# A change to a kernel

A Trainium2 kernel in Tile for eight cores. Each change is traced through the code before it is run; then its result is given, and at the end why.

## The inputs

From the reference program:

~~~python
kernel_name = 'mk_hybrid_d1_jaxref_r4_1b2991'
~~~

The reference program's inputs, by name, type and shape, before any split over the cores:

~~~text
L0_attn_a_x: bfloat16 [2, 1024, 1024]
L0_attn_a_w_attn: bfloat16 [3072, 1024]
L0_attn_a_w_proj: bfloat16 [1024, 1024]
L0_attn_a_adapter_wte: bfloat16 [10, 1024]
L0_attn_a_gating: bfloat16 [1]
L0_attn_b_Wqk_w: bfloat16 [256, 1024]
L0_attn_b_Wqk_b: bfloat16 [256]
L0_attn_b_Wv_w: bfloat16 [128, 1024]
L0_attn_b_Wv_b: bfloat16 [128]
L0_attn_b_Wo_w: bfloat16 [1024, 128]
L0_attn_b_Wo_b: bfloat16 [1024]
L0_ffn_W_base: bfloat16 [1024, 1024]
L0_ffn_b_base: bfloat16 [1024]
L0_ffn_W_router: bfloat16 [8, 1024]
L0_ffn_b_router: bfloat16 [8]
L0_ffn_lora_A: bfloat16 [8, 1024, 16]
L0_ffn_lora_B: bfloat16 [8, 16, 1024]
~~~

## The kernel

This version passes the check below. Parts that the changes do not touch are left out, as marked.

~~~python
import numpy as np
from concourse import bass, mybir
from concourse.kernels.custom_comms.operand import DstId, remote_transfer
from concourse.libnrt import (
    PhysicalAddress,
    get_dma_mask_from_physical,
    logical_to_physical_core_id,
)
F32, BF, F16 = mybir.dt.float32, mybir.dt.bfloat16, mybir.dt.float16
AF = mybir.ActivationFunctionType
ALU = mybir.AluOpType
AX = mybir.AxisListType.X
POOL = mybir.EngineType.Pool
ARMS = 256
THRESH = 115200.0
ALL = [list(range(8))]
def input_shard_spec():
    return {"L0_attn_a_x": ("core_a", None, None)}
def _phys(arm, rank):
    lg = arm.logical % 128
    return logical_to_physical_core_id(
        lg - lg % 8 + rank, arm.node_id_4 & 1, trn_type="TRN2"
    )
def _mask(src, dst, taken, want):
    free = get_dma_mask_from_physical(src, dst) & ~taken
    mine = [e for e in range(16) if free >> e & 1][:want]
    assert len(mine) == want, (src, dst, hex(free))
    return sum(1 << e for e in mine)
def _send(dst_phys, engines, sem, src, dst):
    pa = PhysicalAddress.from_phys(dst_phys)
    return remote_transfer(
        dst_ids=[DstId(rid=pa.rid, pnc=pa.pnc)],
        dma_engine_mask=engines,
        remote_sem=sem,
        src=src,
        dst=dst,
    )
def _consts():
    ident = np.eye(128, dtype=np.float32)
# ... lines 40 to 47 left out
    blk = (np.arange(128)[:, None] // 32 == np.arange(128)[None, :] // 32)
# ... lines 49 to 51 left out
    inv = np.tile(1.0 / np.arange(1, 9, dtype=np.float32), (128, 1))
    c32 = np.concatenate([ident, np.ones((128, 128), np.float32), inv], 1)
    return c16.astype(np.float16), c32.astype(np.float32)
def kernel(tc, ins, outs):
    nc = tc.nc
    I = {k.replace("L0_", ""): v for k, v in ins.items()}
# ... lines 58 to 61 left out
    mm = nc.tensor.matmul
    V, S, G, P = nc.vector, nc.scalar, nc.gpsimd, nc.tensor
# ... lines 64 to 67 left out
    with ExitStack() as es:
        sb = es.enter_context(tc.sbuf_pool(name="sb", bufs=1))
        psum = {}
        def open_psum(name, nx=8):
            psum["nx"] = nx
            if "es" in psum:
                psum["es"].close()
            psum["es"] = ExitStack()
            psum["pool"] = psum["es"].enter_context(tc.psum_pool(name=name, bufs=1, reuse_waits="tile"))
        open_psum("psa")
        es.callback(lambda: psum["es"].close())
        es1 = ExitStack()
        s1 = es1.enter_context(tc.sbuf_pool(name="s1", bufs=1))
        wk = es1.enter_context(tc.sbuf_pool(name="wk1", bufs=2))
        def T(shape, dt, name):
            return sb.tile(shape, dt, name=name)
        def T1(shape, dt, name):
            return s1.tile(shape, dt, name=name)
        def W(shape, dt, tag, bufs=2):
            return wk.tile(shape, dt, name=tag, tag=tag, bufs=bufs)
        def PA(shape=(128, 512), dt=F32):
            return psum["pool"].tile(list(shape), dt, name="A", tag="A", bufs=2)
        def PB(shape=(128, 512), dt=F32):
            return psum["pool"].tile(list(shape), dt, name="B", tag="B", bufs=2)
        def PX(shape=(128, 512), dt=F32):
            return psum["pool"].tile(list(shape), dt, name="X", tag="X", bufs=psum["nx"])
        def PS():
            return psum["pool"].tile([128, 1024], F32, name="S", tag="S", bufs=2)
        c16 = T([128, 512], F16, "c16s")
        cs16 = T1([128, 2048], F16, "cs16")
        c32 = T([128, c32n.shape[1]], F32, "c32s")
        ident, rot = c16[:, 0:128], c16[:, 128:256]
        blk, onesr16 = c16[:, 256:384], c16[:, 384:512]
        cos, sin = cs16[:, 0:1024], cs16[:, 1024:2048]
        ident32, ones32, invk = c32[:, 0:128], c32[:, 128:256], c32[:, 256:264]
        hTa = T1([128, 8, 1024], F16, "hTa")
        waT = T1([128, 8, 768], BF, "waT")
        wan = s1.tile([128, 3, 2, 1024], BF, name="wan", tag="wan")
        xnn = [sb.tile([128, 4, 1024], BF, name=f"xn{h}", tag=f"xn{h}") for h in range(2)]
# ... lines 107 to 109 left out
        SY = nc.sync
        def load_x(t):
            SY.dma_start(out=xn[t], in_=xt_src[t * 128:(t + 1) * 128, :])
        def load_w(s):
            SY.dma_start(out=wan[:, s], in_=wa[s, bass.ds(grp * 256, 256), :].rearrange("(t p) c -> p t c", p=128))
# ... lines 115 to 128 left out
        nc.sync.dma_start(out=wte[:], in_=I["attn_a_adapter_wte"][:, :])
        nc.sync.dma_start(out=wr[:], in_=I["ffn_W_router"][:, :])
        gat = T([128, 1], BF, "gat")
        nc.sync.dma_start(out=c32[:], in_=c32d[:, :])
        nc.sync.dma_start(out=gat[:], in_=I["attn_a_gating"][:].rearrange("(o n) -> o n", o=1).to_broadcast([128, 1]))
        wpT = sb.tile([128, 8, 1024], BF, name="wpT", tag="wpf")
        sb0 = sb
        wbT = T([128, 8, 1024], BF, "wbT")
        wqkr = T([128, 8, 256], BF, "wqkr")
        wvr = T([128, 8, 128], BF, "wvr")
        nc.sync.dma_start_transpose(out=wqkr[:], in_=I["attn_b_Wqk_w"][:, :])
        nc.sync.dma_start_transpose(out=wvr[:], in_=I["attn_b_Wv_w"][:, :])
        woN = T([128, 8, 128], BF, "woN")
        nc.sync.dma_start(out=woN[:], in_=I["attn_b_Wo_w"].rearrange("(t p) c -> p t c", p=128))
        bqk = T([1, 256], BF, "bqk")
        nc.sync.dma_start(out=bqk[:], in_=I["attn_b_Wqk_b"].rearrange("(o n) -> o n", o=1))
        bv = T([1, 128], BF, "bv")
        nc.sync.dma_start(out=bv[:], in_=I["attn_b_Wv_b"].rearrange("(o n) -> o n", o=1))
        nc.sync.dma_start_transpose(out=wpT[:], in_=I["attn_a_w_proj"][:, :])
        nc.sync.dma_start_transpose(out=wbT[:], in_=I["ffn_W_base"][:, :])
        xo = T([128, 2, 1024], BF, "xo")
        nc.sync.dma_start(
            out=xo[:], in_=x[0, bass.ds(grp * 256, 256), :].rearrange("(t p) c -> p t c", p=128)
        )
        lA = T([128, 8, 8, 16], BF, "lA")
        for c in range(8):
            nc.sync.dma_start(
                out=lA[:, c], in_=I["ffn_lora_A"][:, c * 128:(c + 1) * 128, :].rearrange("e p r -> p e r")
            )
        lB = T([128, 1024], BF, "lB")
        nc.sync.dma_start(out=lB[:], in_=I["ffn_lora_B"].rearrange("e r o -> (e r) o"))
        bb = T([128, 1024], BF, "bb")
        nc.sync.dma_start(out=bb[:], in_=I["ffn_b_base"].rearrange("(o n) -> o n", o=1).to_broadcast([128, 1024]))
        wob = T([128, 1024], BF, "wob")
        nc.sync.dma_start(out=wob[:], in_=I["attn_b_Wo_b"].rearrange("(o n) -> o n", o=1).to_broadcast([128, 1024]))
        brt = T([128, 8], BF, "brt")
        nc.sync.dma_start(out=brt[:], in_=I["ffn_b_router"].rearrange("(o n) -> o n", o=1).to_broadcast([128, 8]))
        identb = T([128, 128], BF, "identb")
        V.tensor_copy(identb[:], ident)
        id256 = T([128, 128], BF, "id256")
        V.tensor_scalar(id256[:], ident, 1.0 / 256.0, None, ALU.mult)
        onesrow = T([128, 128], BF, "onesrow")
        V.tensor_copy(onesrow[:], onesr16)
        oneb = T([128, 128], BF, "oneb")
        V.memset(oneb[:], 1.0)
        blk4 = T1([128, 32], BF, "blk4")
        V.tensor_copy(blk4[:], blk[:, 0:128:4])
        one1 = T([1, 256], BF, "one1")
        V.memset(one1[:], 1.0)
        eps = T([128, 1], F32, "eps")
        V.memset(eps[:], 1e-5)
        def rsqrt_eps(dst, var):
            S.activation(dst, var, AF.Ln, bias=eps[:])
            S.activation(dst, dst, AF.Exp, scale=-0.5)
        def bn(src, dst):
            st = W([128, 2, 6], F32, "bnst", 4)
            V.bn_stats(st[:, 0, :], src[:, 0:512])
            V.bn_stats(st[:, 1, :], src[:, 512:1024])
            V.bn_aggr(dst, st[:].rearrange("p a b -> p (a b)"))
        hhs, rss, mvs = {}, {}, {}
        def xstat(*ts):
            sts = []
            for n, t in enumerate(ts):
                st = W([128, 2, 6], F32, "bnst", 4)
                sts.append(st)
                mvs[t] = W([128, 2], F32, "mv1", 4)
                V.bn_stats(st[:, 0, :], xn[t][:, 0:512])
                if n:
                    xrstd(ts[n - 1], sts[n - 1])
                V.bn_stats(st[:, 1, :], xn[t][:, 512:1024])
            return lambda: xrstd(ts[-1], sts[-1])
        def xrstd(t, st):
            V.bn_aggr(mvs[t][:], st[:].rearrange("p a b -> p (a b)"))
            rss[t] = W([128, 1], F32, "rs1", 4)
            rsqrt_eps(rss[t][:], mvs[t][:, 1:2])
        def xnorm(t):
            hhs[t] = W([128, 1024], F16, "hh", 2)
            V.tensor_scalar(hhs[t][:], xn[t], mvs[t][:, 0:1], rss[t][:], ALU.subtract, ALU.mult)
        def xtr(t, evac, alloc):
            p = alloc((128, 1024), F16)
            for c in range(8):
                P.transpose(p[:, c * 128:(c + 1) * 128], hhs[t][:, c * 128:(c + 1) * 128], ident)
            evac(hTa[:, :, t * 128:(t + 1) * 128], p[:].rearrange("p (c n) -> p c n", c=8))
        def wtile(s, t, evac):
            p = (PA if s == 2 else PB)((128, 1024), BF)
            for c in range(8):
                P.transpose(p[:, c * 128:(c + 1) * 128], wan[:, s, t, c * 128:(c + 1) * 128], identb[:])
            col = s * 256 + t * 128
            evac(waT[:, :, col:col + 128], p[:].rearrange("p (c n) -> p c n", c=8))
# ... lines 218 to 221 left out
        def qk_mm(h, which, i, half):
            col = which * 256 + i * 128
            cs = slice(512 * h, 512 * h + 512)
            key = (h, which, i)
            if half == 0:
                qkp[key] = PB()
            p = qkp[key]
            for c in range(4 * half, 4 * half + 4):
                mm(p[:], waT[:, c, col:col + 128], hTa[:, c, cs], start=(c == 0), stop=(c == 7))
            if half == 1:
                qkb[key] = W([128, 512], F16, "qb")
                (S.copy, V.tensor_copy)[h](qkb[key][:], p[:])
        def qk_rot(h, which, i):
            cs = slice(512 * h, 512 * h + 512)
            p, qb = qkp[h, which, i], qkb[h, which, i]
            mm(p[:], rot, qb[:], start=True, stop=True)
            t1 = W([128, 512], F16, "t1")
            V.tensor_tensor(t1[:], qb[:], cos[:, cs], ALU.mult)
            t2 = W([128, 512], F16, "t2")
            V.tensor_tensor(t2[:], p[:], sin[:, cs], ALU.mult)
            dst = (qT, kT)[which]
            V.tensor_tensor(dst[:, i, cs], t1[:], t2[:], ALU.add)
        def vproj(t):
            p = PB()
            ts = slice(t * 128, t * 128 + 128)
            for c in range(8):
                mm(p[:, 0:256], hTa[:, c, ts], waT[:, c, 512:768], start=(c == 0), stop=(c == 7))
            V.tensor_copy(vv[:, t, :], p[:, 0:256])
# ... lines 250 to 253 left out
        EN = mybir.EngineType
# ... lines 255 to 286 left out
        def adapter_kv():
            p = PB((128, 1024), BF)
            for c in range(8):
                P.transpose(p[:, c * 16:c * 16 + 10], wte[:, c * 128:(c + 1) * 128], identb[0:10, 0:10])
                P.transpose(p[:, 256 + c * 8:256 + c * 8 + 8], wr[:, c * 128:(c + 1) * 128], identb[0:8, 0:8])
            pv = p[:, 0:128].rearrange("p (c n) -> p c n", c=8)
            for j in range(4):
                V.tensor_copy(wteT[:, :, 32 * j:32 * j + 10], pv[:, :, 0:10])
            V.tensor_copy(wrT[:], p[:, 256:320].rearrange("p (c n) -> p c n", c=8))
        def adapter_k():
            for i in range(2):
                p = PB()
                for c in range(8):
                    mm(p[:, 0:128], waT[:, c, 256 + i * 128:384 + i * 128], wteT[:, c, :], start=(c == 0), stop=(c == 7))
                V.tensor_tensor(akb[:, i, :], p[:, 0:128], blk, ALU.mult)
        def adapter_v():
            p = PB()
            for c in range(8):
                mm(p[:, 0:256], wteT[:, c, :], waT[:, c, 512:768], start=(c == 0), stop=(c == 7))
            for i in range(2):
                V.tensor_tensor(avb[:, i, :], p[:, i * 128:(i + 1) * 128], blk, ALU.mult)
# ... lines 308 to 325 left out
        def adapter2(h):
            pa, ex = ad[h]
            sm = W([128, 32], F32, "asm", 1)
            V.tensor_reduce(sm[:], ex[:], AX, ALU.add)
            rc = W([128, 32], F32, "arc", 1)
            V.reciprocal(rc[:], sm[:])
            rg = W([128, 32], F32, "arg", 1)
            V.tensor_scalar(rg[:], rc[:], gat[:, 0:1], None, ALU.mult)
            V.tensor_tensor(pa[:, :, 0:10], ex[:], rg[:].rearrange("p (g o) -> p g o", o=1).to_broadcast([128, 32, 10]), ALU.mult)
        def adapter3(h):
            pa, ex = ad[h]
            pat = PB((128, 1024), F16)
            for u in range(4):
                for i in range(2):
                    g0 = (u * 2 + i) * 4
                    P.transpose(pat[:, i * 512 + u * 128:i * 512 + (u + 1) * 128],
                                pa[:, g0:g0 + 4, :].rearrange("p g n -> p (g n)"), ident)
            pas = W([128, 1024], F16, "pas", 1)
            V.tensor_copy(pas[:], pat[:])
            ad[h] = pas
        def adapter4(h):
            pas = ad[h]
            for i in range(2):
                p = PB()
                mm(p[:], avb[:, i, :], pas[:, i * 512:(i + 1) * 512], start=True, stop=True)
                V.tensor_copy(ya[:, i, h * 512:(h + 1) * 512], p[:])
        yT = T([128, 4, 2, 256], F16, "yT")
        yA = T([128, 8, 256], F16, "yA")
        kvA = T([128, 4, 1024], F16, "kvA")
        def slow_tiles():
            slow = s1.tile([128, 6144], BF, name="slow", tag="wan")
            mwide, mrow = slow[:, 0:1920], slow[:, 3072:5120].rearrange("p (i q) -> p i q", i=2)
            mt = slow[:, 2048:3072].rearrange("p (t n) -> p t n", t=8)
            G.memset(mwide, 0.0)
            G.affine_select(
                mwide, mwide, pattern=[[-1, 1920]], compare_op=ALU.is_ge, fill=-1e30,
                base=896, channel_multiplier=1,
            )
            G.memset(mt, 0.0)
            return mwide, mt, T1([128, 16, 4], F32, "mxa"), mrow
        def max_pass(i, mwide, mt, mxa, mrow):
            for qt in range(8):
                L = (qt + 1) * 128
# ... lines 369 to 386 left out
        def attn(i, Q, mrow):
            yp, dp = PA(), PA()
            nkb = 4 * Q + 4
            for kb in range(nkb):
# ... lines 391 to 394 left out
                pts = []
                for jj in range(2):
                    s = PS()
                    for j2 in range(2):
                        j = 2 * jj + j2
                        r = slice(32 * j, 32 * j + 32)
                        mm(s[:, j2 * 512:j2 * 512 + w], kT[r, i, ks], qT[r, i, q0:q0 + w], start=True, stop=False)
                        mm(s[:, j2 * 512:j2 * 512 + w], onesrow[r, :], mrow[r, i, q0:q0 + w], start=False, stop=True)
                    pt = W([128, 2, 512], BF, "pt", 7)
                    S.activation(pt[:, :, 0:w], s[:].rearrange("p (j q) -> p j q", j=2)[:, :, 0:w], AF.Exp,
                                 scale=float(32 ** -0.5))
                    if q0 == 128 * kb:
                        G.affine_select(pt[:, :, 0:128], pt[:, :, 0:128], pattern=[[0, 2], [1, 128]],
                                        compare_op=ALU.is_ge, fill=0.0, base=0, channel_multiplier=-1)
                    pts.append(pt)
                for lhs_ones, acc in ((False, yp), (True, dp)):
                    for j in range(4):
                        r = slice(32 * j, 32 * j + 32)
                        l = oneb[:, 0:32] if lhs_ones else vv[:, kb, i * 128 + 32 * j:i * 128 + 32 * j + 32]
                        mm(acc[r, o:512], l, pts[j // 2][:, j % 2, 0:w], start=(kb == 0), stop=(kb == nkb - 1))
            rc = W([128, 512], F32, "rc", 1)
            V.reciprocal(rc[:], dp[:])
            yn = W([128, 512], F32, "ys", 1)
            V.tensor_tensor(yn[:], yp[:], rc[:], ALU.mult)
            cs = slice(512 * Q, 512 * Q + 512)
            G.tensor_tensor(yT[:, 2 * Q:2 * Q + 2, i, :], yn[:].rearrange("p (d q) -> p d q", d=2),
                            ya[:, i, cs].rearrange("p (d q) -> p d q", d=2), ALU.add)
        def attn_fast(i, Q, fill, prev=None):
            nkb = 4 * Q + 4
            acc = []
            todo = []
            def av(kb, pts, o, w):
                for n in range(2):
                    for j in range(4):
                        vc = i * 128 + 32 * j
                        l = oneb[:, 0:32] if n else vv[:, kb, vc:vc + 32]
                        mm(acc[n][32 * j:32 * j + 32, o:512], l, pts[j // 2][:, j % 2, 0:w],
                           start=(kb == 0), stop=(kb == nkb - 1))
            for kb in range(nkb):
                q0 = max(512 * Q, 128 * kb)
                w = 512 * (Q + 1) - q0
                pts = []
                for jj in range(2):
                    s = PS()
                    for j2 in range(2):
                        r = slice(64 * jj + 32 * j2, 64 * jj + 32 * j2 + 32)
                        mm(s[:, j2 * 512:j2 * 512 + w], kT[r, i, kb * 128:kb * 128 + 128], qT[r, i, q0:q0 + w],
                           start=True, stop=True)
                    pt = W([128, 2, 512], BF, "pt", 7)
                    S.activation(pt[:, :, 0:w], s[:].rearrange("p (j q) -> p j q", j=2)[:, :, 0:w], AF.Exp,
                                 scale=float(32 ** -0.5))
                    if q0 == 128 * kb:
                        G.affine_select(pt[:, :, 0:128], pt[:, :, 0:128], pattern=[[0, 2], [1, 128]],
                                        compare_op=ALU.is_ge, fill=0.0, base=0, channel_multiplier=-1)
                    pts.append(pt)
                fill()
                fill()
                if kb == 0:
                    if prev:
                        prev()
                    acc += [PA(), PA()]
                    yp, dp = acc
                todo.append((kb, pts, q0 - 512 * Q, w))
                if len(todo) > 2:
                    av(*todo.pop(0))
# ... lines 460 to 462 left out
            def add_adapter(d=None):
                if d is None:
                    V.tensor_tensor(yv, yv, ya[:, i, 512 * Q:512 * Q + 512].rearrange("p (d q) -> p d q", d=2), ALU.add)
                else:
                    q0 = 512 * Q + 256 * d
                    V.tensor_tensor(yv[:, d], yv[:, d], ya[:, i, q0:q0 + 256], ALU.add)
            def unit_end(final=False):
                rc = W([128, 512], F32, "rc", 1)
                for d in range(2) if final else (None,):
                    qs = slice(0, 512) if d is None else slice(256 * d, 256 * d + 256)
                    S.activation(rc[:, qs], dp[:, qs], AF.Ln)
                    S.activation(rc[:, qs], rc[:, qs], AF.Exp, scale=-1.0)
                    if final:
                        V.tensor_tensor(yv[:, d], yp[:, qs], rc[:, qs], ALU.mult)
                        add_adapter(d)
                    else:
                        V.tensor_tensor(yv, yp[:].rearrange("p (d q) -> p d q", d=2), rc[:].rearrange("p (d q) -> p d q", d=2), ALU.mult)
            return unit_end, add_adapter
        woP = s1.tile([128, 8, 256], BF, name="woP", tag="wan")
        wqk2 = sb.tile([128, 2, 8, 8, 32], BF, name="wqk2", tag="xn0")
        wvo = sb.tile([128, 4096], BF, name="wvo", tag="xn1")
        wq2, wk2 = wqk2[:, 0], wqk2[:, 1]
        wv2 = wvo[:, 0:2048].rearrange("p (c h e) -> p c h e", c=8, h=8)
        woT = wvo[:, 2048:4096].rearrange("p (i o) -> p i o", i=2)
        bias2 = T([1, 3, 8, 32], BF, "bias2")
        def prep_wo():
            G.memset(woP[:], 0.0)
            G.tensor_copy(woP[:].rearrange("p t (h e) -> p t h e", e=32)[:, :, :, 0:16],
                          woN[:].rearrange("p t (h e) -> p t h e", e=16))
        def prep_woT(i):
            p = PB((128, 1024), BF)
            for t in range(8):
                P.transpose(p[:, t * 128:(t + 1) * 128], woP[:, t, i * 128:(i + 1) * 128], identb[:])
            V.tensor_copy(woT[:, i, :], p[:])
        def prep_qk(n):
            raw = wqkr[:].rearrange("p c (h e two) -> p (c h) e two", e=16, two=2)
            w2 = (wq2, wk2)[n]
            G.memset(w2, 0.0)
            G.tensor_copy(w2.rearrange("p c h e -> p (c h) e")[:, :, 0:16], raw[:, :, :, n])
        def prep_v():
            G.memset(wvo[:, 0:2048], 0.0)
            G.tensor_copy(wv2.rearrange("p c h e -> p (c h) e")[:, :, 0:16],
                          wvr[:].rearrange("p c (h e) -> p (c h) e", e=16))
        def prep_b():
            G.memset(bias2[:], 0.0)
            for n in range(2):
                G.tensor_copy(bias2[0:1, n, :, 0:16], bqk[0:1, :].rearrange("p (h e two) -> p h e two", e=16, two=2)[:, :, :, n])
            G.memset(bias2[0:1, 1, :, 16:17], -256.0)
            G.tensor_copy(bias2[0:1, 2, :, 0:16], bv[0:1, :].rearrange("p (h e) -> p h e", e=16))
        nmx = W([128, 2], F32, "nmx", 1)
        okf = T1([1, 1], mybir.dt.int32, "okf")
        sqs = {}
        def norm_sq(h):
            cs = slice(512 * h, 512 * h + 512)
            for n, m in enumerate((qT, kT)):
                sqs[h, n] = W([128, 2, 512], BF, "sq", 2)
                V.tensor_tensor(sqs[h, n][:], m[:, :, cs], m[:, :, cs], ALU.mult)
        def norm_max(h):
            p = PB()
            for n in range(4):
                mm(p[32 * n:32 * n + 32, :], blk4[:], sqs[h, n // 2][:, n % 2, :], start=True, stop=True)
            V.tensor_reduce(nmx[:, h:h + 1], p[:], AX, ALU.max)
        nm1 = W([128, 1], F32, "nm1", 1)
        def bound1():
            V.tensor_tensor(nm1[:], nmx[:, 0:1], nmx[:, 1:2], ALU.max)
        def bound2():
            p = PB()
            mm(p[0:1, 0:128], nm1[:], ident32, start=True, stop=True)
            nr = W([1, 128], F32, "nr", 1)
            V.tensor_copy(nr[:], p[0:1, 0:128])
            npr = W([1, 64], F32, "npr", 1)
            V.tensor_tensor(npr[:], nr[:, 0:64], nr[:, 64:128], ALU.mult)
            nx = W([1, 1], F32, "nx", 1)
            V.tensor_reduce(nx[:], npr[:], AX, ALU.max)
            V.tensor_scalar(okf[:], nx[:], THRESH, None, ALU.is_le)
        L = lambda f, *a: (lambda: f(*a))
        work = []
        def fill():
            if work:
                work.pop(0)()
        def drain():
            while work:
                work.pop(0)()
        evac4 = (V.tensor_copy, PB)
        def seq(*fs):
            return lambda: [f() for f in fs]
        def qkm(*a):
            return seq(L(qk_mm, *a, 0), L(qk_mm, *a, 1))
        def xst(t):
            xstat(t)()
        adds = []
        def unit(i, Q, prev):
            end, add = attn_fast(i, Q, fill, prev)
            adds.append(add)
            drain()
            return end
        work += [seq(L(vproj, 2), L(xst, 4)), seq(L(vproj, 3), L(xnorm, 4)), seq(qkm(0, 1, 1), L(xst, 5)),
                 seq(L(xtr, 4, *evac4), L(xnorm, 5)), seq(qkm(0, 0, 1), L(xst, 6)),
# ... lines 561 to 569 left out
        ec = ExitStack()
        cc = ec.enter_context(tc.collective(replica_groups=ALL, shared_outs=[yA[:], kvA[:]], sems=2, alternate_barrier_sems=True))
        work += [L(prep_b), seq(L(adapter4, 0), L(norm_sq, 1)), L(prep_v), L(adapter1, 1), seq(L(norm_max, 1), L(bound1)), adds[0],
                 L(adapter2, 1), L(bound2), adds[1], L(adapter3, 1), L(prep_woT, 0), L(adapter4, 1), L(prep_woT, 1), adds[2]]
        end = unit(1, 1, end)
        end(True)
        ok = nc.values_load(okf[:], min_val=0, max_val=1)
        with tc.If(ok == 0):
# ... lines 578 to 582 left out
        for arm in tc.SwitchCoreId([POOL], n=ARMS):
            me = arm.logical % 8
            g, ch = me % 4, me - me % 4
            src = _phys(arm, me)
            taken, tr = 0, []
            for d in range(4):
                dst = _phys(arm, ch + d)
                m = _mask(src, dst, taken, 4)
                taken |= m
                tr.append(_send(dst, m, cc.sems[0].sem, yT[:, d], yA[:, 2 * g:2 * g + 2, :]))
            cc.remote_dma_fused(tr)
        cc.wait_inc(cc.sems[0], 16, acquire=[yA[:]])
        es1.close()
        sb = es.enter_context(tc.sbuf_pool(name="s2", bufs=1, reuse_waits="tile"))
        wk = es.enter_context(tc.sbuf_pool(name="wk2", bufs=2, reuse_waits="tile"))
        def half(o):
            return slice(512 * o, 512 * o + 512)
        class Ln:
            def __init__(self, x, t):
                self.x, self.t = x[:, t, :], t
                self.st = W([128, 2, 6], F32, "bnst", 4)
            def stat(self, o):
                V.bn_stats(self.st[:, o, :], self.x[:, half(o)])
            def rstd(self):
                self.m2 = W([128, 2], F32, "m2", 2)
                self.rs = W([128, 1], F32, "rs", 2)
                self.nmr = W([128, 1], F32, "nmr", 2)
                V.bn_aggr(self.m2[:], self.st[:].rearrange("p a b -> p (a b)"))
                rsqrt_eps(self.rs[:], self.m2[:, 1:2])
                V.scalar_tensor_tensor(self.nmr[:], self.m2[:, 0:1], -1.0, self.rs[:], ALU.mult, ALU.mult)
            def norm(self, nv=640):
                self.h = W([128, 1024], F16, "h", 2)
                V.tensor_scalar(self.h[:, 0:nv], self.x[:, 0:nv], self.m2[:, 0:1], self.rs[:], ALU.subtract, ALU.mult)
                if nv < 1024:
                    S.activation(self.h[:, 640:1024], self.x[:, 640:1024], AF.Identity, bias=self.nmr[:], scale=self.rs[:])
            def tr(self, hT):
                ts = slice(self.t * 128, self.t * 128 + 128)
                for o, cp in ((0, V.tensor_copy), (1, S.copy)):
                    p = PX((128, 512), F16)
                    for c in range(4):
                        cc_ = slice((4 * o + c) * 128, (4 * o + c + 1) * 128)
                        P.transpose(p[:, c * 128:(c + 1) * 128], self.h[:, cc_], ident)
                    cp(hT[:, 4 * o:4 * o + 4, ts], p[:].rearrange("p (c n) -> p c n", c=4))
        class Ffn:
            def __init__(self, mmx, resid, xmid, xout):
                self.mmx, self.resid, self.xmid, self.xout = mmx, resid, xmid, xout
                self.hT = W([128, 8, 256], F16, "hT", 2)
                self.ln = [Ln(xmid, t) for t in range(2)]
                self.px, self.m, self.wx, self.hw, self.pb, self.xb = {}, {}, {}, {}, {}, {}
            def x(self, t, o):
                self.px[t, o] = PX()
                self.mmx(t, o, self.px[t, o][:])
            def xev(self, t, o):
                V.tensor_tensor(self.xmid[:, t, half(o)], self.px[t, o][:], self.resid(t, o), ALU.add)
                if o == 1:
                    self.xb[t] = W([128, 1024], F32, "xb", 2)
                    G.tensor_tensor(self.xb[t][:], self.xmid[:, t, :], bb[:], ALU.add)
            def proj(self, t):
                ts = slice(t * 128, t * 128 + 128)
                self.m[t] = m = PX()
                for c in range(8):
                    mm(m[:, 0:8], self.hT[:, c, ts], wrT[:, c, :], start=(c == 0), stop=(c == 7))
                for c in range(8):
                    mm(m[:, 128:256], lA[:, c].rearrange("p e r -> p (e r)"), self.hT[:, c, ts], start=(c == 0), stop=(c == 7))
            def router(self, t):
# ... lines 648 to 658 left out
                V.tensor_scalar(wx[:], z[:].rearrange("p (e o) -> p e o", o=1).to_broadcast([128, 8, 16]), nt[:], 0.0,
                                ALU.add, ALU.max)
            def lora(self, t):
                m = self.m[t]
                mm(m[:, 256:384], self.wx[t][:].rearrange("p e r -> p (e r)"), ident, start=True, stop=True)
                wxT = W([128, 128], F32, "wxT", 2)
                S.copy(wxT[:], m[:, 256:384])
                self.hw[t] = W([128, 128], F16, "hw", 2)
                V.tensor_tensor(self.hw[t][:], m[:, 128:256], wxT[:], ALU.mult)
            def base(self, t, o):
                self.pb[t, o] = PX()
                ts = slice(t * 128, t * 128 + 128)
                for c in range(8):
                    mm(self.pb[t, o][:], self.hT[:, c, ts], wbT[:, c, half(o)], start=(c == 0), stop=False)
            def out(self, t, o):
                mm(self.pb[t, o][:], self.hw[t][:], lB[:, half(o)], start=False, stop=True)
                V.tensor_tensor(self.xout[:, t, half(o)], self.pb[t, o][:], self.xb[t][:, half(o)], ALU.add)
            def front_x(self):
                f, l0 = self, self.ln[0]
                f.x(0, 0)
                f.xev(0, 0)
                f.x(0, 1)
                l0.stat(0)
                f.xev(0, 1)
                l0.stat(1)
            def front_y(self, early=False):
                f, (l0, l1) = self, self.ln
                f.x(1, 0)
                f.xev(1, 0)
                if not early:
                    l0.rstd()
                f.x(1, 1)
                if not early:
                    l0.norm()
                l1.stat(0)
                if not early:
                    l0.tr(f.hT)
                f.xev(1, 1)
                l1.stat(1)
                f.proj(0)
                l1.rstd()
                f.base(0, 0)
                l1.norm()
                f.router(0)
                l1.tr(f.hT)
                f.lora(0)
                f.base(0, 1)
                f.out(0, 0)
        x1 = sb.tile([128, 2, 1024], F32, name="x1", tag="x13")
        x2 = T([128, 2, 1024], F32, "x2")
        def proj_a(t, o, p):
            for c in range(8):
                mm(p, yA[:, c, t * 128:(t + 1) * 128], wpT[:, c, half(o)], start=(c == 0), stop=(c == 7))
        open_psum("psd")
        f = Ffn(proj_a, lambda t, o: xo[:, t, half(o)], x1, x2)
        f.front_x()
        f.front_y()
        n2 = [Ln(x2, t) for t in range(2)]
        x2b = [W([128, 1024], F32, "xb", 2) for _ in range(2)]
        hT = W([128, 8, 256], F16, "hT", 2)
        q2 = T([128, 2, 256], F16, "q2")
        q2m = T([128, 2, 256], F16, "q2m")
        kv = T([128, 1024], F16, "kv")
        pkv = {}
        def qk2(n, w2, t0, nt, dst):
            if n not in pkv:
                pkv[n] = PX()
            p = pkv[n][:].rearrange("p (i q) -> p i q", i=2)
            ts = slice(t0 * 128, (t0 + nt) * 128)
            for i in range(2):
                for c in range(8):
                    mm(p[:, i, ts], w2[:, c, 4 * i:4 * i + 4, :].rearrange("p h e -> p (h e)"), hT[:, c, ts], start=(c == 0), stop=False)
                mm(p[:, i, ts], bias2[0:1, n, 4 * i:4 * i + 4, :].rearrange("p h e -> p (h e)"), one1[0:1, 0:128 * nt],
                   start=False, stop=True)
            S.copy(dst.rearrange("p (i q) -> p i q", i=2)[:, :, ts], p[:, :, ts])
        def v2(t):
            if 2 not in pkv:
                pkv[2] = PX()
            p = pkv[2][:, t * 256:(t + 1) * 256]
            for c in range(8):
                mm(p, hT[:, c, t * 128:(t + 1) * 128], wv2[:, c].rearrange("p h e -> p (h e)"), start=(c == 0), stop=False)
            mm(p, one1[0:1, 0:128], bias2[0:1, 2].rearrange("p h e -> p (h e)"), start=False, stop=True)
            V.tensor_copy(kv[:, 512 + t * 256:512 + (t + 1) * 256], p)
        def add_wob(t):
            G.tensor_tensor(x2b[t][:], x2[:, t, :], wob[:], ALU.add)
        n2[0].stat(0)
        f.proj(1)
        f.out(0, 1)
        f.router(1)
        n2[0].stat(1)
        f.base(1, 0)
        n2[0].rstd()
        n2[0].norm()
        f.lora(1)
        n2[0].tr(hT)
        f.out(1, 0)
        n2[1].stat(0)
        f.base(1, 1)
        f.out(1, 1)
        n2[1].stat(1)
        n2[1].rstd()
        qk2(1, wk2, 0, 1, kv[:, 0:512])
        v2(0)
        n2[1].norm()
        n2[1].tr(hT)
        qk2(1, wk2, 1, 1, kv[:, 0:512])
        v2(1)
        for arm in tc.SwitchCoreId([POOL], n=ARMS):
            me = arm.logical % 8
            g, ch = me % 4, me - me % 4
            src = _phys(arm, me)
            taken, tr = 0, []
            for d in range(4):
                dst = _phys(arm, ch + d)
                m = _mask(src, dst, taken, 4)
                taken |= m
                tr.append(_send(dst, m, cc.sems[1].sem, kv[:, :], kvA[:, g, :]))
            cc.remote_dma_fused(tr)
        for t in range(2):
            add_wob(t)
        qk2(0, wq2, 0, 2, q2[:].rearrange("p i q -> p (i q)"))
        cc.wait_inc(cc.sems[1], 16, acquire=[kvA[:]])
        ec.close()
        fin = [sb0.tile([128, 8, 1024], BF, name="fin0", tag="wpf"), T([128, 8, 1024], BF, "fin1")]
        ov = out.rearrange("b (g t p) c -> t p (b g) c", g=4, p=128)
        cc = es.enter_context(tc.collective(replica_groups=ALL, shared_outs=[fin[0][:], fin[1][:]], sems=4, alternate_barrier_sems=True))
        open_psum("psb", 3)
        mxb = T([128, 4, 4, 2], F32, "mxb")
        mtb = T([128, 4, 128], BF, "mtb")
        V.memset(mtb[:], 0.0)
        y2 = T([128, 2, 256], F16, "y2")
        kk4 = kvA[:].rearrange("p k (i n) -> p k i n", n=256)
        x3 = sb.tile([128, 2, 1024], F32, name="x3", tag="x13")
        x4 = T([128, 2, 1024], BF, "x4")
        order = [(0, 0), (1, 0), (0, 1), (1, 1)]
        def mpair(g, n):
            if g > 3:
                return
            i, t = order[g]
            jj, h = n // 2, n % 2
            ps2 = [PX(), PX()]
            for u in range(2):
                r = slice(64 * jj + 32 * u, 64 * jj + 32 * u + 32)
                mm(ps2[u][:], q2[r, i, t * 128:t * 128 + 128], kk4[r, 2 * h:2 * h + 2, i, :], start=True, stop=True)
            for u in range(2):
                V.tensor_reduce(mxb[:, g, 2 * jj + u, h:h + 1], ps2[u][:], AX, ALU.max)
        def mfin1(g):
            if g > 3:
                return
            V.tensor_tensor(mtb[:, g, :].rearrange("p (j n) -> p j n", n=32)[:, :, 16], mxb[:, g, :, 0], mxb[:, g, :, 1], ALU.max)
        def mfin2(g):
            if g > 3:
                return
            i, t = order[g]
            p = PX()
            mm(p[:, 0:128], mtb[:, g, :], id256[:], start=True, stop=True)
            ts = slice(t * 128, t * 128 + 128)
            V.tensor_tensor(q2m[:, i, ts], p[:, 0:128], q2[:, i, ts], ALU.add)
        accs, epts = {}, {}
        def es_(g, hf, jj):
            i, t = order[g]
            s = PS()
            for b4 in range(4):
                kk, tt = 2 * hf + b4 // 2, b4 % 2
                for j2 in range(2):
                    r = slice(64 * jj + 32 * j2, 64 * jj + 32 * j2 + 32)
                    c0 = j2 * 512 + b4 * 128
                    mm(s[:, c0:c0 + 128], kvA[r, kk, i * 256 + tt * 128:i * 256 + tt * 128 + 128], q2m[r, i, t * 128:t * 128 + 128],
                       start=True, stop=True)
            pt = W([128, 2, 512], BF, "pt", 6)
            S.activation(pt[:].rearrange("p a b -> p (a b)"), s[:], AF.Exp)
            epts[hf, jj] = pt
        def eav(g, hf):
            i, t = order[g]
            if hf == 0:
                accs[g] = psum["pool"].tile([128, 256], F32, name="acc", tag="acc", bufs=1)
            a = accs[g]
            for n in range(2):
                for b4 in range(4):
                    kk, tt = 2 * hf + b4 // 2, b4 % 2
                    for j in range(4):
                        vo = 512 + tt * 256 + i * 128 + 32 * j
                        l = oneb[:, 0:32] if n else kvA[:, kk, vo:vo + 32]
                        mm(a[32 * j:32 * j + 32, 128 * n:128 * n + 128], l, epts[hf, j // 2][:, j % 2, b4 * 128:b4 * 128 + 128],
                           start=(hf == 0 and b4 == 0 and n == 0), stop=(hf == 1 and b4 == 3 and n == 1))
        def efin(g):
            i, t = order[g]
            a = accs[g]
            rc = W([128, 128], F32, "rc", 2)
            S.activation(rc[:], a[:, 128:256], AF.Ln)
            S.activation(rc[:], rc[:], AF.Exp, scale=-1.0)
            V.scalar_tensor_tensor(y2[:, i, t * 128:t * 128 + 128], a[:, 0:128], float(128 ** -0.5), rc[:], ALU.mult, ALU.mult)
        def proj_b(t, o, p):
            for i in range(2):
                mm(p, y2[:, i, t * 128:(t + 1) * 128], woT[:, i, half(o)], start=(i == 0), stop=(i == 1))
        f = Ffn(proj_b, lambda t, o: x2b[t][:, half(o)], x3, x4)
        for n in range(4):
            mpair(0, n)
        mfin1(0)
        mpair(1, 0)
        mfin2(0)
        for g in range(3):
            es_(g, 0, 0)
            if g:
                efin(g - 1)
            mpair(g + 1, 1)
            es_(g, 0, 1)
            mpair(g + 1, 2)
            es_(g, 1, 0)
            eav(g, 0)
            mpair(g + 1, 3)
            es_(g, 1, 1)
            mfin1(g + 1)
            mpair(g + 2, 0)
            mfin2(g + 1)
            eav(g, 1)
        es_(3, 0, 0)
        efin(2)
        f.x(0, 0)
        f.xev(0, 0)
        es_(3, 0, 1)
        f.x(0, 1)
        f.ln[0].stat(0)
        f.xev(0, 1)
        es_(3, 1, 0)
        eav(3, 0)
        f.ln[0].stat(1)
        es_(3, 1, 1)
        f.ln[0].rstd()
        f.ln[0].norm(1024)
        eav(3, 1)
        efin(3)
        f.ln[0].tr(f.hT)
        def ship(n, t, cs):
            for arm in tc.SwitchCoreId([POOL], n=ARMS):
                me = arm.logical % 8
                src, dst = _phys(arm, me), _phys(arm, 0)
                cc.remote_dma_fused([_send(dst, get_dma_mask_from_physical(src, dst), cc.sems[n].sem, x4[:, t, cs], fin[t][:, me, cs])])
                if me == 0:
                    cnt = sum(bin(get_dma_mask_from_physical(_phys(arm, r), dst)).count("1") for r in range(8))
                    cc.wait_inc(cc.sems[n], cnt, acquire=[fin[t][:, :, cs]])
            with tc.If(pid == 0):
                for h in range(2):
                    nc.sync.dma_start(out=ov[t][:, 4 * h:4 * h + 4, cs], in_=fin[t][:, 4 * h:4 * h + 4, cs])
        open_psum("psg")
        f.front_y(True)
        ship(0, 0, half(0))
        f.out(0, 1)
        ship(1, 0, half(1))
        f.proj(1)
        f.router(1)
        f.base(1, 0)
        f.lora(1)
        f.out(1, 0)
        ship(2, 1, half(0))
        f.base(1, 1)
        f.out(1, 1)
        ship(3, 1, half(1))
~~~

## The check

Each version is built for the chip and then run in the instruction-level simulator with its race detector on. The run must end, and the outputs must be finite and agree with the reference within bounds. A version can fail by a data race, a semaphore race, a deadlock, NaN or inf, wrong values, a read of memory that it has not written, or a refusal by the build. The simulator fills memory that was never written with NaN and refuses most reads of bytes that still belong to an earlier tile. Tile gives a tile its slot at its first write; tiles of one tag take their slots in the order in which the code first writes them, while other ready work may be reordered; a deadlock over slots is found when the kernel is built.

## Change 1, to the kernel above

~~~diff
--- before.py
+++ after.py
@@ -165,6 +165,10 @@
         nc.sync.dma_start(out=brt[:], in_=I["ffn_b_router"].rearrange("(o n) -> o n", o=1).to_broadcast([128, 8]))
         identb = T([128, 128], BF, "identb")
         V.tensor_copy(identb[:], ident)
+        blkf = T([128, 128], F32, "blkf")
+        V.tensor_copy(blkf[:], blk)
+        den_m = T([128, 1], F32, "den_m")
+        V.tensor_reduce(den_m[:], ident.rearrange("p (j n) -> p j n", n=32)[:, :, 16], AX, ALU.add)
         id256 = T([128, 128], BF, "id256")
         V.tensor_scalar(id256[:], ident, 1.0 / 256.0, None, ALU.mult)
         onesrow = T([128, 128], BF, "onesrow")
@@ -507,7 +511,8 @@
             G.memset(bias2[:], 0.0)
             for n in range(2):
                 G.tensor_copy(bias2[0:1, n, :, 0:16], bqk[0:1, :].rearrange("p (h e two) -> p h e two", e=16, two=2)[:, :, :, n])
-            G.memset(bias2[0:1, 1, :, 16:17], -256.0)
+            G.memset(bias2[0:1, 1:3, :, 16:17], -256.0)
+            G.memset(bias2[0:1, 2, :, 16:17], 1.0)
             G.tensor_copy(bias2[0:1, 2, :, 0:16], bv[0:1, :].rearrange("p (h e) -> p h e", e=16))
         nmx = W([128, 2], F32, "nmx", 1)
         okf = T1([1, 1], mybir.dt.int32, "okf")
@@ -772,40 +777,51 @@
                 dst = _phys(arm, ch + d)
                 m = _mask(src, dst, taken, 4)
                 taken |= m
-                tr.append(_send(dst, m, cc.sems[1].sem, kv[:, :], kvA[:, g, :]))
+                tr.append(_send(dst, m, cc.sems[1].sem, kv[:, :], kvA[:, (g - d) % 4, :]))
             cc.remote_dma_fused(tr)
         for t in range(2):
             add_wob(t)
         qk2(0, wq2, 0, 2, q2[:].rearrange("p i q -> p (i q)"))
+        open_psum("psb", 3)
+        mxb = T([128, 4, 4, 3], F32, "mxb")
+        mtb = T([128, 4, 128], BF, "mtb")
+        V.memset(mtb[:], 0.0)
+        y2 = T([128, 2, 256], F16, "y2")
+        kk4 = kvA[:].rearrange("p k (i n) -> p k i n", n=256)
+        order = [(0, 0), (1, 0), (0, 1), (1, 1)]
+        def mpair(g, n):
+            if g > 3:
+                return
+            i, t = order[g]
+            ps2 = [PX(), PX()]
+            for jj in range(2) if n > 1 else (n,):
+                for u in range(2):
+                    j = 2 * jj + u
+                    r = slice(32 * j, 32 * j + 32)
+                    if n < 2:
+                        rhs, o = kk4[r, 1:3, i, :], ps2[u][:]
+                    else:
+                        rhs = kk4[r, 3, i, :] if n == 2 else kv[r, i * 256:i * 256 + 256]
+                        o = ps2[u][:, jj * 256:jj * 256 + 256]
+                    mm(o, q2[r, i, t * 128:t * 128 + 128], rhs, start=True, stop=True)
+            for u in range(2):
+                if n < 2:
+                    V.tensor_reduce(mxb[:, g, 2 * n + u, 0:1], ps2[u][:], AX, ALU.max)
+                else:
+                    V.tensor_reduce(mxb[:, g, u:4:2, n - 1], ps2[u][:].rearrange("p (j n) -> p j n", j=2), AX, ALU.max)
+        for g in range(4):
+            mpair(g, 3)
         cc.wait_inc(cc.sems[1], 16, acquire=[kvA[:]])
         ec.close()
         fin = [sb0.tile([128, 8, 1024], BF, name="fin0", tag="wpf"), T([128, 8, 1024], BF, "fin1")]
         ov = out.rearrange("b (g t p) c -> t p (b g) c", g=4, p=128)
         cc = es.enter_context(tc.collective(replica_groups=ALL, shared_outs=[fin[0][:], fin[1][:]], sems=4, alternate_barrier_sems=True))
-        open_psum("psb", 3)
-        mxb = T([128, 4, 4, 2], F32, "mxb")
-        mtb = T([128, 4, 128], BF, "mtb")
-        V.memset(mtb[:], 0.0)
-        y2 = T([128, 2, 256], F16, "y2")
-        kk4 = kvA[:].rearrange("p k (i n) -> p k i n", n=256)
         x3 = sb.tile([128, 2, 1024], F32, name="x3", tag="x13")
         x4 = T([128, 2, 1024], BF, "x4")
-        order = [(0, 0), (1, 0), (0, 1), (1, 1)]
-        def mpair(g, n):
-            if g > 3:
-                return
-            i, t = order[g]
-            jj, h = n // 2, n % 2
-            ps2 = [PX(), PX()]
-            for u in range(2):
-                r = slice(64 * jj + 32 * u, 64 * jj + 32 * u + 32)
-                mm(ps2[u][:], q2[r, i, t * 128:t * 128 + 128], kk4[r, 2 * h:2 * h + 2, i, :], start=True, stop=True)
-            for u in range(2):
-                V.tensor_reduce(mxb[:, g, 2 * jj + u, h:h + 1], ps2[u][:], AX, ALU.max)
         def mfin1(g):
             if g > 3:
                 return
-            V.tensor_tensor(mtb[:, g, :].rearrange("p (j n) -> p j n", n=32)[:, :, 16], mxb[:, g, :, 0], mxb[:, g, :, 1], ALU.max)
+            V.tensor_reduce(mtb[:, g, :].rearrange("p (j n) -> p j n", n=32)[:, :, 16], mxb[:, g], AX, ALU.max)
         def mfin2(g):
             if g > 3:
                 return
@@ -814,7 +830,7 @@
             mm(p[:, 0:128], mtb[:, g, :], id256[:], start=True, stop=True)
             ts = slice(t * 128, t * 128 + 128)
             V.tensor_tensor(q2m[:, i, ts], p[:, 0:128], q2[:, i, ts], ALU.add)
-        accs, epts = {}, {}
+        accs, epts, rcs = {}, {}, {}
         def es_(g, hf, jj):
             i, t = order[g]
             s = PS()
@@ -831,28 +847,33 @@
         def eav(g, hf):
             i, t = order[g]
             if hf == 0:
-                accs[g] = psum["pool"].tile([128, 256], F32, name="acc", tag="acc", bufs=1)
+                accs[g] = psum["pool"].tile([128, 128], F32, name="acc", tag="acc", bufs=1)
             a = accs[g]
-            for n in range(2):
-                for b4 in range(4):
-                    kk, tt = 2 * hf + b4 // 2, b4 % 2
-                    for j in range(4):
-                        vo = 512 + tt * 256 + i * 128 + 32 * j
-                        l = oneb[:, 0:32] if n else kvA[:, kk, vo:vo + 32]
-                        mm(a[32 * j:32 * j + 32, 128 * n:128 * n + 128], l, epts[hf, j // 2][:, j % 2, b4 * 128:b4 * 128 + 128],
-                           start=(hf == 0 and b4 == 0 and n == 0), stop=(hf == 1 and b4 == 3 and n == 1))
-        def efin(g):
+            for b4 in range(4):
+                kk, tt = 2 * hf + b4 // 2, b4 % 2
+                for j in range(4):
+                    vo = 512 + tt * 256 + i * 128 + 32 * j
+                    mm(a[32 * j:32 * j + 32, :], kvA[:, kk, vo:vo + 32], epts[hf, j // 2][:, j % 2, b4 * 128:b4 * 128 + 128],
+                       start=(hf == 0 and b4 == 0), stop=(hf == 1 and b4 == 3))
+        def efin1(g):
+            a = accs[g]
+            dn = W([128, 128], F32, "dn", 2)
+            S.activation(dn[:], a[:], AF.Copy, scale=den_m[:, 0:1])
+            p = PX()
+            mm(p[:, 0:128], blkf[:], dn[:], start=True, stop=True)
+            rc = W([128, 128], F32, "rc", 2)
+            S.activation(rc[:], p[:, 0:128], AF.Ln)
+            S.activation(rc[:], rc[:], AF.Exp, scale=-1.0)
+            rcs[g] = rc
+        def efin2(g):
             i, t = order[g]
-            a = accs[g]
-            rc = W([128, 128], F32, "rc", 2)
-            S.activation(rc[:], a[:, 128:256], AF.Ln)
-            S.activation(rc[:], rc[:], AF.Exp, scale=-1.0)
-            V.scalar_tensor_tensor(y2[:, i, t * 128:t * 128 + 128], a[:, 0:128], float(128 ** -0.5), rc[:], ALU.mult, ALU.mult)
+            V.scalar_tensor_tensor(y2[:, i, t * 128:t * 128 + 128], accs[g][:], float(128 ** -0.5), rcs[g][:], ALU.mult, ALU.mult)
         def proj_b(t, o, p):
             for i in range(2):
                 mm(p, y2[:, i, t * 128:(t + 1) * 128], woT[:, i, half(o)], start=(i == 0), stop=(i == 1))
         f = Ffn(proj_b, lambda t, o: x2b[t][:, half(o)], x3, x4)
-        for n in range(4):
+        l0, l1 = f.ln
+        for n in range(3):
             mpair(0, n)
         mfin1(0)
         mpair(1, 0)
@@ -860,35 +881,38 @@
         for g in range(3):
             es_(g, 0, 0)
             if g:
-                efin(g - 1)
+                efin1(g - 1)
+            es_(g, 0, 1)
             mpair(g + 1, 1)
-            es_(g, 0, 1)
+            if g:
+                efin2(g - 1)
+            es_(g, 1, 0)
             mpair(g + 1, 2)
-            es_(g, 1, 0)
+            mfin1(g + 1)
             eav(g, 0)
-            mpair(g + 1, 3)
             es_(g, 1, 1)
-            mfin1(g + 1)
             mpair(g + 2, 0)
             mfin2(g + 1)
             eav(g, 1)
         es_(3, 0, 0)
-        efin(2)
+        efin1(2)
         f.x(0, 0)
         f.xev(0, 0)
         es_(3, 0, 1)
         f.x(0, 1)
-        f.ln[0].stat(0)
+        l0.stat(0)
+        efin2(2)
         f.xev(0, 1)
         es_(3, 1, 0)
         eav(3, 0)
-        f.ln[0].stat(1)
+        l0.stat(1)
         es_(3, 1, 1)
-        f.ln[0].rstd()
-        f.ln[0].norm(1024)
+        l0.rstd()
+        l0.norm(1024)
         eav(3, 1)
-        efin(3)
-        f.ln[0].tr(f.hT)
+        efin1(3)
+        efin2(3)
+        l0.tr(f.hT)
         def ship(n, t, cs):
             for arm in tc.SwitchCoreId([POOL], n=ARMS):
                 me = arm.logical % 8
~~~

### Trace

1. The diff in order, by place.
   - Setup: `blkf` F32 [128,128], `den_m` F32 [128,1] from `ident`.
   - `prep_b`: element 16 of each head in bias row 2 becomes 1.0.
   - Second exchange: destination slot `(g - d) % 4` of `kvA`.
   - `open_psum("psb", 3)`, `mxb` (now [128,4,4,3]), `mtb`, `y2`, `mpair` move above `cc.wait_inc(cc.sems[1]...)`; four `mpair(g, 3)` run there on `kv`.
   - `mpair` body: n=0,1 read slots 1:3; n=2 reads slot 3; n=3 reads `kv`; the last two put both jj halves in one X tile.
   - `mfin1`: a reduce into BF `mtb`.
   - `eav`: `acc` is [128,128] with no ones pass. `efin` is split into `efin1` (extra PX, tag "dn") and `efin2`.
   - The loop order changes.

2. Setup. `ident.rearrange("p (j n) -> p j n", n=32)[:, :, 16]` is [128,4]; partition p holds a one only where p = 32j+16, so `den_m` is 1 on partitions 16, 48, 80, 112 and 0 elsewhere. `blkf` copies `blk`; the packing of `c16` is in omitted lines of `_consts`, but the printed `blk` is the 32-block mask. Both are written before any reader. Growth is about 0.5 KiB plus two 512-byte "dn" buffers, which is small.

3. `bias2`. The memset over `1:3` writes -256 to rows 1 and 2, then row 2 gets 1.0. The bv copy touches 0:16 only. All are on G, on overlapping bytes that Tile tracks. Is V's element 16 then exactly 1? `prep_v` zeroes columns 16..31 of each head, so the projection adds 0 and the bias adds 1.0, exact in bf16 and F16.

4. Slots. On receiver d, sender g writes slot (g-d)%4. For d=0: slots 0,1,2,3; for d=1: g=0→3, 1→0, 2→1, 3→2; for d=3: g=0→1, 1→2, 2→3, 3→0. Each is a permutation, and slot 0 is the core's own kv. Does any reader depend on slot order? `es_` and `eav` use the same kk for K and V and apply no mask, so the sum is over the same key set. Masks and semaphore counts are unchanged: four senders with four engines each give 16.

5. Reads before the wait. `mpair(g, 3)` reads `kv[r, i*256:i*256+256]`, `q2` and no `kvA`. `kv` is filled by `qk2(1,...)`, and `q2` by `qk2(0, wq2, 0, 2, ...)` just above. The transfer only reads `kv`, so these are two reads. The `kk4` line builds a view only; reads of its data come after `acquire=[kvA[:]]`.

6. PSUM pools. "psd" used eight X banks; its last reads are the `S.copy` in `qk2` and `V.tensor_copy` in `v2`, and "psb" opens with `reuse_waits="tile"`. "psb" needs X 3 + S 2x2 + acc 1 = 8 banks. It fits.

7. The maximum's coverage. n=0 gives j=0,1 and n=1 gives j=2,3 over slots 1,2, at index 0. n=2 writes `mxb[:, g, u:4:2, 1]`, i.e. j=u and u+2; n=3 the same at index 2 for own keys. The view "p (j n)" has j equal to jj, so j=2*jj+u matches. All 12 entries per g are written before `mfin1(g)`: `mpair(g,3)` before the wait, `mpair(g+2,0)` one trip ahead, 1 and 2 within the trip. For g=0, n runs 0,1,2 before the loop. Values are right if the matmuls land.

8. PSUM writes inside `mpair` for n=2 and n=3. Take `mpair(0, 3)`, the first. `ps2 = [PX(), PX()]`, call the banks A and B. The loop issues:
   - jj=0,u=0: r=0:32, A columns 0:256, start=True
   - jj=0,u=1: r=32:64, B columns 0:256
   - jj=1,u=0: r=64:96, A columns 256:512
   - jj=1,u=1: r=96:128, B columns 256:512

   Each stationary operand is `q2[r, i, 128 columns]`, K=32 and M=128, so every output spans all four quadrants. Bank A is therefore written from row tile 0 and row tile 64, bank B from row tiles 32 and 96. Does anything separate the first and third matmul? No reader of A lies between them; both reduces come after all four. They are on one queue. The Trainium skill's tensor engine page states that matmuls in distinct row groups run concurrently, starting about 4 ns apart, while 256 columns take over 100 ns. Completion in program order does not keep them from overlapping. Its PSUM page states that different row tiles may not access one bank at once, that software must synchronise them, and that two such writes into one bank and quadrant raise the collision error, with four or more fp32 columns per matmul. Tile gives queue order only between two TensorE instructions, so no semaphore is inserted within one tile. Disjoint columns do not help.

9. Do other places share a bank between row tiles? The removed `mpair` fixed jj per call, so each `ps2[u]` had one row tile. `es_` has jj fixed and j2 choosing the 512-column bank: one row tile per bank. `attn_fast` does the same. `eav`, `norm_max` and `lora` use K=128. `qk2` follows K=128 with K=1 at partition 0, whose rows overlap. `mpair(·,0)` and `mpair(·,1)` keep one row tile per bank. Only the new n=2 and n=3 forms mix them. The second `start=True` clears bits, not data, so values alone would survive in order.

10. `mfin1`. `V.tensor_reduce` with max writes BF from `mxb[:, g]` [128,4,3] to [128,4]. Could this be a low-precision refusal? A maximum selects and does not sum; rounding to BF happened before in the tensor_tensor too. The builder's rule is not visible, so a small risk remains.

11. Denominator. `a[32j+16, q]` sums 1 times exp. `dn` keeps only those rows, and `blkf.T @ dn` spreads each over its 32 rows. Row 16 of `y2` becomes 128**-0.5, but `woP` is zero at elements 16..31, so `woT` rows there are zero. `AF.Copy` with a [P,1] scale reads PSUM on ScalarE, legal for the memory; how the builder treats scale with Copy is not shown. The product is finite.

12. Slots and order. `acc` has one buffer: `efin2(g-1)` precedes `eav(g,0)` in trips 1 and 2, and `efin2(2)` precedes `eav(3,0)`. PE order `es_(g,0,0)`, blkf matmul, `es_(g,0,1)` waits on `dn`, which waits on the earlier `eav(g-1,1)`. X needs two for `mpair` and one for `mfin2` or `efin1`, each freed by a V or S read already queued. `pt` peaks at four of six. `f.x(0,0)` reads `y2` t=0, finished by `efin2(1)`. There is no cycle.

13. Weighing. The arithmetic, exchange, slots and lifetimes close. What remains is step 8: unsynchronised writes from row tiles 0 and 64 to one bank and quadrant, reached first in `mpair(0, 3)` and present on any schedule that keeps them back to back. The builder risks in steps 10 and 11 would come earlier but are weak. The forecast is a PSUM bank conflict between two TensorE writes.

Verdict before the run: it fails with a data race (chance of passing: 20 in 100).

### Result

The version failed with a data race.

~~~text
concourse.bass_interp.WorkerRaceCondition: Worker process crashed during simulation: 1 (exit code 1), 2 (exit code 1), 3 (exit code 1), 4 (exit code 1), 5 (exit code 1), 6 (exit code 1), 7 (exit code 1), 8 (exit code 1)
Worker 1 raised bass_rust.PsumBankConflict: PSUM bank conflict (core 0): PE WRITE(X_3151) and the earlier PE WRITE(X_3151) both use PSUM bank 0, partitions 0-31, and nothing orders them: the earlier instruction is PE instruction #1687 and engine PE is only synchronized with PE instructions through #1685. PSUM collision: two Tensor Engine matmuls from different row tiles (stationary operands at SBUF partitions 0 and 64, tiling mode 32x128) write the same PSUM bank quadrant (partitions 0-127 and 0-127) without ordering. The PE array runs different row tiles of one tiling mode concurrently; on tr [cut]
Prior Instruction I-3153 :  PE Matmult out=[dt.float32@X_3151_set:[[512, 128], [1, 256]]] in=[dt.float16@kv_2697_set:[[1024, 32], [1, 256]], dt.float16@q2_2695_set:[[512, 32], [1, 128]]] start_tensor_calc=True stop_tensor_calc=True tile_size=(32, 128) tile_position=(0, 0) ldweights=False  layer=timed_kernel
Current Instruction I-3155 :  PE Matmult out=[dt.float32@X_3151_set+256:[[512, 128], [1, 256]]] in=[dt.float16@kv_2697_set+65536:[[1024, 32], [1, 256]], dt.float16@q2_2695_set+32768:[[512, 32], [1, 128]]] start_tensor_calc=True stop_tensor_calc=True tile_size=(32, 128) tile_position=(64, 0) ldweights=False  update:S[PE_88]+=3 layer=timed_kernel
Prior Instruction Traceback:
File "kernel.py", line 813, in kernel
mpair(g, 3)
File "kernel.py", line 806, in mpair
mm(o, q2[r, i, t * 128:t * 128 + 128], rhs, start=True, stop=True)
~~~

## Trying a fix

Step 8 found this fault: I-3153 and I-3155 write X_3151 at columns 0 and 256 from row tiles 0 and 64, unordered, in `mpair(g, 3)`; the message is cut at "on tr". Both two-half forms, n=2 and n=3, need one X tile per row tile.

~~~diff
--- before.py
+++ after.py
@@ -794,20 +794,17 @@
                 return
             i, t = order[g]
-            ps2 = [PX(), PX()]
+            w, k = (512, 0) if n < 2 else (256, n - 1)
             for jj in range(2) if n > 1 else (n,):
+                ps2 = [PX(), PX()]
                 for u in range(2):
                     j = 2 * jj + u
                     r = slice(32 * j, 32 * j + 32)
                     if n < 2:
-                        rhs, o = kk4[r, 1:3, i, :], ps2[u][:]
+                        rhs = kk4[r, 1:3, i, :]
                     else:
                         rhs = kk4[r, 3, i, :] if n == 2 else kv[r, i * 256:i * 256 + 256]
-                        o = ps2[u][:, jj * 256:jj * 256 + 256]
-                    mm(o, q2[r, i, t * 128:t * 128 + 128], rhs, start=True, stop=True)
-            for u in range(2):
-                if n < 2:
-                    V.tensor_reduce(mxb[:, g, 2 * n + u, 0:1], ps2[u][:], AX, ALU.max)
-                else:
-                    V.tensor_reduce(mxb[:, g, u:4:2, n - 1], ps2[u][:].rearrange("p (j n) -> p j n", j=2), AX, ALU.max)
+                    mm(ps2[u][:, 0:w], q2[r, i, t * 128:t * 128 + 128], rhs, start=True, stop=True)
+                for u in range(2):
+                    V.tensor_reduce(mxb[:, g, 2 * jj + u, k:k + 1], ps2[u][:, 0:w], AX, ALU.max)
         for g in range(4):
             mpair(g, 3)
~~~

Each X tile now receives one matmul from one row tile, and a later tile in its slot waits for the reduce that reads it. All twelve entries of `mxb` per g are still written. The forms n=2 and n=3 now take four X tiles in two pairs, with three buffers; each pair is freed by its own reduces, so no cycle arises. The build got past the steps 10 and 11 doubts, but the value of `AF.Copy` with a pointer scale is still untested. Chance of passing: 85 in 100.

The patched version passed the check.

The run confirms the patch, which cures the fault: each X tile of `mpair` gets one matmul from one row tile. The patched version was not run on a chip. The two half-width forms give up the shared bank, taking four X tiles and four reduces a call instead of two; the early own-key pass stays. The n=2 form, which the failing run never reached, was mended with n=3 and not tested alone.

## Why change 1 failed

The rule is that of the Trainium skill's PSUM page: different row tiles may not access one bank at the same time, so software must order their writes to one bank and quadrant. Before the change each call fixed jj, so a bank took one matmul, and the next X tile in its slot waited for the V reduce. A chip would be harmed: error 1004 was measured at four or more fp32 columns, and these have 256 (not run).

The trace in hindsight. Step 8 decided it, and named the first call in which it shows. One count is false but harmless: step 12 says that `pt` peaks at four of six, while in the order of the code only three are live, since `eav(g, 0)` consumes two before `es_(g, 1, 1)` makes the fourth. The patched version keeps the BF `V.tensor_reduce` in `mfin1` and the `AF.Copy` with `scale=den_m[:, 0:1]`; the failing version had already been built with both, and the pass shows that the outputs which depend on them agree with the reference within bounds. It also keeps the slot rotation, the denominator row and the early `open_psum`, which supports steps 3, 4, 6 and 11 in the simulator. Step 2 leaned on the packing of `c16` in left-out lines of `_consts`.

To carry over. When matmuls that use only part of the array's rows are regrouped so that several outputs share one PSUM bank, look at the row tile in which each stationary operand starts. Two matmuls of one tiling mode from different row tiles that write one bank and quadrant need a wait or an explicit drain that orders them, or a bank each, since disjoint columns and queue order do not protect them.
